# A change to a kernel

A Trainium2 kernel in raw Bass. Each change is traced through the code before it is run; then its result is given, and at the end why.

## The inputs

From the reference program:

~~~python
kernel_name = 'mk_adaln_ffn_d1_seqx_r2_c54201'
_drawn_inputs = setup_inputs
def setup_inputs(seed: int=0):
    np.random.seed(seed)
    _w = jnp.asarray
    def _rec_inputs():
        import jax
        import jax.numpy as jnp
        _rk = jax.random.key(seed)
        x = -0.000125 + 0.9999 * jax.random.normal(jax.random.fold_in(_rk, 1), (8, 512, 1024), jnp.float32)
        _lenS = 512 - jax.random.randint(jax.random.fold_in(_rk, 7), (8,), 0, max(1, 512 // 4) + 1, jnp.int32)
        _lenS2 = 512 - jax.random.randint(jax.random.fold_in(_rk, 8), (8,), 0, max(1, 512 // 4) + 1, jnp.int32)
        cond_2048 = 0.000782532 + 0.100527 * jax.random.normal(jax.random.fold_in(_rk, 11), (8, 1024), jnp.float32)
        return (x, cond_2048)
    x, cond_2048 = _rec_inputs()
    def _L0_cond_setup():
        import jax, jax.numpy as jnp
        import numpy as np
        key = jax.random.key(seed)
        k1, k2, k3 = jax.random.split(key, 3)
        B, L, D, K = (4, 2048, 1024, 4)
        x = jax.random.normal(k1, (B, L, D), dtype=jnp.float32)
        w = jax.random.normal(k2, (K, 1, D), dtype=jnp.float32) * 0.1
        b = jax.random.normal(k3, (D,), dtype=jnp.float32) * 0.1
        return {'x': x, 'w': w, 'b': b}
    _L0_cond_all = _L0_cond_setup()
    _L0_cond_in = {k: v for k, v in _L0_cond_all.items() if k in ('b',)}
    del _L0_cond_all
    def _L0_ffn_setup():
        import jax, jax.numpy as jnp
        import numpy as np
        B, S, H, E = (2, 2048, 1024, 8)
        key = jax.random.key(seed)
        k1, k2, k3 = jax.random.split(key, 3)
        x = jax.random.normal(k1, (B, S, H), dtype=jnp.float32)
        w_router = jax.random.normal(k2, (E, H), dtype=jnp.float32) * (1.0 / np.sqrt(H))
        w_experts = jax.random.normal(k3, (E, H, H), dtype=jnp.float32) * (1.0 / np.sqrt(H))
        return {'x': x, 'w_router': w_router, 'w_experts': w_experts}
    _L0_ffn_all = _L0_ffn_setup()
    _L0_ffn_in = {k: v for k, v in _L0_ffn_all.items() if k in ('w_router', 'w_experts')}
    del _L0_ffn_all
    return {'x': x, 'cond_2048': cond_2048, 'L0_cond_b': _L0_cond_in['b'], 'L0_ffn_w_router': _L0_ffn_in['w_router'], 'L0_ffn_w_experts': _L0_ffn_in['w_experts']}
def setup_inputs(seed=0):
    import zlib
    import numpy as np
    out = dict(_drawn_inputs(seed))
    spreads = {}
    factors = {}
    for name, (base, spread) in spreads.items():
        noise = np.random.default_rng([zlib.crc32(name.encode()), seed]).standard_normal(out[name].shape)
        drawn = base * np.exp(spread * noise) if base else spread * noise
        out[name] = jnp.asarray(drawn.astype(out[name].dtype))
    for name, factor in factors.items():
        out[name] = (out[name] * factor).astype(out[name].dtype)
    return out
~~~

## The kernel

This version passes the check below. Parts that the changes do not touch are left out, as marked.

~~~python
from contextlib import ExitStack
import numpy as np
import concourse.bass as bass
from concourse import mybir
ALU = mybir.AluOpType
ACT = mybir.ActivationFunctionType
AX = mybir.AxisListType
F32 = mybir.dt.float32
F32R = mybir.dt.float32r
BF16 = mybir.dt.bfloat16
I32 = mybir.dt.int32
U32 = mybir.dt.uint32
P = 128
BATCH, SEQ, H, TAPS, EXPERTS = 8, 512, 1024, 8, 8
TOKENS = BATCH * SEQ
HC = H // P
GROUP = 2
GROUPS = BATCH // GROUP
GT = GROUP * SEQ
TPG = GT // P
TILES = TOKENS // P
# ... lines 22 to 28 left out
N_PE = 5
N_DVE = HC - N_PE
# ... lines 31 to 33 left out
STEPS = SEQ // PHASES
X_LEN = GROUP * (SEQ + PHASES)
PE_UNITS = GROUPS * N_PE
DVE_UNITS = GROUPS * N_DVE
PE_RING = 3
DVE_RING = 4
# ... lines 40 to 47 stand in the diff
    order, done, marks = [], {}, 0
    for pair in range(0, DVE_UNITS, 2):
        last = {}
        for k in range(TAPS - 1):
            for m in (pair, pair + 1):
                order.append((m, k, last.get(m)))
                marks += 1 if k < TAPS - 2 else GROUP
                last[m] = marks
                done[m] = marks
    return order, done
TAP_ORDER, TAPS_DONE = tap_order()
# ... lines 59 to 64 stand in the diff
SLOTS = FIRST + ROUNDS * RING + 3
FILL = 8
FILL_PARTS = P // EXPERTS
C_IDENT = 0
C_CHANNEL = P
# ... lines 70 to 78 left out
C_SPLIT = C_PART + 1
C_SLOT = C_SPLIT + TILES
C_TOKEN = C_SLOT + SLOTS
# ... lines 82 to 85 left out
N_CONST = C_BIAS_V + N_PE * SUB
def constants(conv_w, conv_b, router):
# ... lines 88 to 101 left out
    c[:, C_SLOT:C_SLOT + SLOTS] = np.arange(SLOTS)
    tile = np.arange(TILES)
    c[:, C_TOKEN:C_TOKEN + TILES] = tile // TPG * GT + tile % TPG + PHASES * p[:, None]
    c[:, C_TAPS:C_BIAS] = conv_w[:, N_PE * P:].reshape(TAPS, N_DVE, P).transpose(2, 1, 0).reshape(P, -1)
    c[:, C_BIAS:C_ROUTER] = conv_b[N_PE * P:].reshape(N_DVE, P).transpose(1, 0)
    c[:, C_ROUTER:C_BIAS_V] = router[:, N_PE * P:].reshape(EXPERTS, N_DVE, P).transpose(2, 1, 0).reshape(P, -1)
# ... lines 108 to 111 left out
def lay_out_x(x):
    v = x.reshape(GROUPS, GROUP, SEQ, H)
    out = np.zeros((GROUPS, HC, P, X_LEN), x.dtype)
    by_phase = v[..., :N_PE * P].reshape(GROUPS, GROUP, STEPS, PHASES, N_PE, SUB, CH).transpose(0, 4, 3, 6, 5, 1, 2)
    a = out[:, :N_PE].reshape(GROUPS, N_PE, PHASES, CH, SUB, GROUP, STEPS + 1)
    a[..., 1:] = by_phase
    plain = v[..., N_PE * P:].reshape(GROUPS, GROUP, SEQ, N_DVE, P).transpose(0, 3, 4, 1, 2)
    b = out[:, N_PE:].reshape(GROUPS, N_DVE, P, GROUP, SEQ + PHASES)
    b[..., PHASES:] = plain
    return out
def lay_out_bands(w):
    out = np.zeros((PHASES, CH, N_PE, SUB, 2, PHASES), w.dtype)
    v = w[:, :N_PE * P].reshape(TAPS, N_PE, SUB, CH)
# ... lines 125 to 130 left out
    return out.reshape(P, N_PE, SUB, 2, PHASES)
# ... lines 132 to 136 left out
def by_channel(v):
    a = v[..., :N_PE * P].reshape(-1, N_PE, SUB, CH)
    return np.broadcast_to(a.transpose(3, 1, 2, 0), (PHASES, CH, N_PE, SUB, a.shape[0])).reshape(P, N_PE, SUB, a.shape[0])
def build(nc, x_t, x_rows, conv_v, conv_full, router_v, experts, consts, out):
    ctx = ExitStack()
    with ctx:
# ... lines 143 to 146 left out
        def sem(name):
            return ctx.enter_context(nc.semaphore(name))
# ... lines 149 to 166 left out
        bands = over("bands", [P, N_PE, SUB, 2, P], w_at + 14 * KB)
        router_d = over("router_d", [P, N_PE, SUB, PHASES * EXPERTS], w_at + 54 * KB)
        y_cols = [over(f"y_cols{k}", [P, HC, P], slot_at + 8 * KB + 4 * KB * k) for k in range(RING)]
        stage = [over("rows_even", [P, TPG, H], slot_at), over("rows_odd", [P, TPG, H], raw_at)]
        rows_last = over("rows_last", [P, TPG, H], x_at)
# ... lines 172 to 174 left out
        router_w = over("router_w", [P, N_PE, SUB, EXPERTS], raw_at + 5 * KB)
        cmp = over("cmp", [P, 3, SLOTS, EXPERTS], pre_at + 4 * GT)
        cst = sb("cst", [P, N_CONST])
        warm = sb("warm", [P, 2])
        before = sb("before", [P, 2 * P], BF16)
        token = sb("token", [P, TILES], I32)
        top = sb("top", [P, TPG])
        pick = sb("pick", [P, TPG, EXPERTS])
        chosen = sb("chosen", [P, TPG, EXPERTS], BF16)
        place = sb("place", [P, TPG + 1, EXPERTS])
        pos = sb("pos", [P, TPG])
        pos_i = sb("pos_i", [P, GROUPS, TPG], I32)
        at_i = sb("at_i", [P, 2, TPG], I32)
        id_pos = sb("id_pos", [P, GROUPS, TPG], I32)
        per = sb("per", [P, 12, EXPERTS])
        tab = sb("tab", [P, 3, SLOTS])
        one = sb("one", [P, 16])
        tab_i = sb("tab_i", [P, 3, SLOTS], I32)
        load_f = sb("load_f", [P, EXPERTS])
        load_i = sb("load_i", [P, EXPERTS], I32)
        one_i = sb("one_i", [P, 8], I32)
# ... lines 196 to 201 left out
        def const(at, n=EXPERTS):
            return cst[:, at:at + n]
        taps = const(C_TAPS, N_DVE * TAPS).rearrange("p (c k) -> p c k", c=N_DVE)
        bias = const(C_BIAS, N_DVE)
        router_p = const(C_ROUTER, N_DVE * EXPERTS).rearrange("p (c e) -> p c e", c=N_DVE)
        bias_v = const(C_BIAS_V, N_PE * SUB).rearrange("p (c s) -> p c s", c=N_PE)
# ... lines 208 to 213 left out
        def rows_of(g):
            return rows_last if g == LAST else stage[g % 2]
# ... lines 216 to 220 left out
        def logit_ps(g):
            return ps[:, 4 + g % 2, 0:TPG * EXPERTS]
        def rank_ps(g):
            return ps[:, 4 + g % 2, TPG * EXPERTS:(2 * TPG + 1) * EXPERTS].rearrange("p (t e) -> p t e", t=TPG + 1)
        band_in = sem("band_in")
        band_full = [sem(f"band_full{c}") for c in range(BUILT, N_PE)]
        router_in = sem("router_in")
        const_in = sem("const_in")
        count_in = sem("count_in")
# ... lines 230 to 232 left out
        router_ready = sem("router_ready")
        before_ready = sem("before_ready")
# ... lines 235 to 246 left out
        turned = sem("turned")
        turn_copied = sem("turn_copied")
        y_out = [sem(f"y_out{n}") for n in range(2)]
        id_out = sem("id_out")
        rest_out = sem("rest_out")
# ... lines 252 to 257 stand in the diff
        w_split = sem("w_split")
        y_got = [sem(f"y_got{k}") for k in range(RING)]
        ids_first_in = sem("ids_first_in")
        ids_in = sem("ids_in")
        idx_ready = sem("idx_ready")
        dma_allowed = sem("dma_allowed")
        x_got = [sem(f"x_got{k}") for k in range(RING)]
        y_blocks = sem("y_blocks")
# ... lines 266 to 278 left out
        def _(sp):
            def load_pe(n):
                if n >= PE_RING:
                    sp.wait_ge(conv_mm, n - PE_RING + 1)
                sp.dma_start(x_all[:, n % PE_RING, :], x_t[n // N_PE, n % N_PE]).then_inc(x_in[n % PE_RING], 16)
            def load_dve(m):
# ... lines 285 to 287 left out
                sp.dma_start(x_all[:, s, :], x_t[m // N_DVE, N_PE + m % N_DVE]).then_inc(x_in[s], 16)
# ... lines 289 to 306 left out
            load_pe(3)
            load_dve(3)
            sp.dma_start(count_f[:, :], consts[:, N_CONST:]).then_inc(count_in, 16)
            sp.wait_ge(no_token_ready, 1)
            sp.dma_start(id_sorted.rearrange("(p n) o -> p (n o)", p=P), no_token[:, :]).then_inc(no_token_out, 16)
# ... lines 312 to 318 stand in the diff
            sp.wait_ge(first_known, 1)
            sp.wait_ge(y_out[0], 2 * TPG * 16)
            sp.wait_ge(y_out[1], TPG * 16)
            load_first(0)
            load_first(1)
            sp.wait_ge(no_token_out, 16)
            e = sp.value_load(one_i[0:1, 0:1], min_val=0, max_val=EXPERTS - 1)
            for c in range(HC):
                load_raw(e, c)
            sp.wait_ge(id_out, LAST * TPG * 16)
# ... lines 329 to 332 left out
            sp.wait_ge(table_ready, 1)
            loads = sp.value_load(one_i[0:1, 1:2], min_val=0, max_val=EXPERTS - 1)
# ... lines 335 to 341 left out
        def _(act):
            def load_dve(m):
                act.dma_start(x_all[:, PE_RING + m, :], x_t[0, N_PE + m]).then_inc(x_in[PE_RING + m], 16)
# ... lines 345 to 350 left out
            def seed(m):
                c = m % N_DVE
                if m >= PRE_RING:
                    act.wait_ge(taps_done, TAPS_DONE[m - PRE_RING])
                act.wait_ge(x_in[PE_RING + m % DVE_RING], (m // DVE_RING + 1) * 16)
                nc.scalar.activation(y_pre[:, m % PRE_RING, :].rearrange("p (b t) -> p b t", b=GROUP),
                                     x_dve(m)[:, :, PHASES:], ACT.Identity, bias=bias[:, c:c + 1],
                                     scale=taps[:, c, ACT_TAP:ACT_TAP + 1]).then_inc(tap_seed, 1)
            def spread_router(j):
                return nc.scalar.activation(router_d[:, :, :, j * EXPERTS:(j + 1) * EXPERTS].rearrange("p c s e -> p (c s) e"),
                                            router_w[:, :, :, :].rearrange("p c s e -> p (c s) e"), ACT.Identity,
                                            scale=const(C_PHASE + j, 1))
            def copy_conv(g, c):
                n = g * N_PE + c
                if g:
                    act.wait_ge(logit_done, nth_turn(g - 1, c) + 1)
                act.wait_ge(conv_mm, n + 1)
                for q in range(SUB):
                    cp = nc.scalar.activation(y_tile(c, q), conv_ps(n, q), ACT.Identity,
                                              bias=bias_v[:, c, q:q + 1])
                cp.then_inc(conv_out, 1)
            def copy_rows(g, c):
# ... lines 373 to 378 stand in the diff
                    act.wait_ge(taps_done, TAPS_DONE[DVE_UNITS - 1])
                for h in range(2):
                    act.wait_ge(turned, n * 2 + h + 1)
                    if c < N_PE:
                        to = rows_of(g)[:, :, c * P + h * (P // 2):c * P + (h + 1) * (P // 2)].rearrange("p j (q i) -> p q j i", i=CH)
                        cp = nc.scalar.copy(to, turn_ps[h].rearrange("p (q j i) -> p q j i", q=SUB // 2, j=PHASES))
                    else:
                        cp = nc.scalar.copy(rows_of(g)[:, 4 * h:4 * h + 4, c * P:(c + 1) * P],
                                            turn_ps[h].rearrange("p (j n) -> p j n", j=TPG // 2))
                    cp.then_inc(turn_copied, 1)
            def high(n, c):
                act.wait_ge(raw_in[c], (n + 1) * 16)
                nc.scalar.copy(w_sb[:, c * H:(c + 1) * H], w_raw[:, c, :]).then_inc(w_hi, 1)
            def lead_row(t):
                return act.value_load(lead_i[0:1, t:t + 1], min_val=0, max_val=COLUMNS - 1)
            def slot_row(t):
                return act.value_load(tab_i[0:1, 0, bass.ds(t, 1)], min_val=0, max_val=COLUMNS - 1)
            def high_y(t, k):
                act.wait_ge(y_blocks, t + 1)
                nc.scalar.copy(ys[:, HI, k, :, :].rearrange("p c s -> p (c s)"),
                               y_cols[k][:, :, :].rearrange("p c s -> p (c s)")).then_inc(ys_hi, 1)
            def high_w(t):
                new = act.value_load(tab_i[0:1, 2, bass.ds(t, 1)], min_val=0, max_val=1)
                with act.If(new == 1):
                    nth = act.value_load(tab_i[0:1, 1, bass.ds(t, 1)], min_val=1, max_val=EXPERTS - 1)
                    for c in range(HC):
                        act.wait_ge(gemm_chunk, (t - 1) * HC + (c + 1))
                        high(nth, c)
            seed(0)
            seed(1)
# ... lines 409 to 411 left out
            sp_.then_inc(router_ready, 1)
            copy_conv(0, 0)
            seed(2)
            copy_conv(0, 1)
            copy_rows(0, 0)
            copy_conv(0, 2)
            copy_rows(0, 1)
            seed(3)
# ... lines 420 to 473 stand in the diff
            load_y(act, slot_row(FIRST + 1), (FIRST + 1) % RING)
# ... lines 475 to 480 stand in the diff
                    for k in range(RING):
                        t = i * RING + (FIRST + k)
                        high_y(t + 1, (FIRST + k + 1) % RING)
                        load_y(act, slot_row(t + 3), (FIRST + k + 1) % RING)
                        high_w(t + 1)
        @block.vector
        def _(dve):
            V = nc.vector
            V.memset(warm[:, :], 0.0).then_inc(warm_zero, 1)
            def band(c):
                return (bands[:, c, :, :, :].rearrange("p s a (j i) -> p (s a) j i", i=CH),
                        band_v[:, c, :, :, :].rearrange("p s a j -> p (s a) j").unsqueeze(3).to_broadcast([P, 2 * SUB, PHASES, CH]),
                        const(C_CHANNEL, CH).unsqueeze(1).unsqueeze(1).to_broadcast([P, 2 * SUB, PHASES, CH]))
# ... lines 494 to 497 left out
            def add_taps(n):
                for m, k, last in TAP_ORDER[at[0]:at[0] + n]:
                    c = m % N_DVE
                    if last is None:
                        dve.wait_ge(x_in[PE_RING + m % DVE_RING], (m // DVE_RING + 1) * 16)
                        dve.wait_ge(tap_seed, m + 1)
                    else:
                        dve.wait_ge(taps_done, last)
                    y = y_pre[:, m % PRE_RING, :].rearrange("p (b t) -> p b t", b=GROUP)
                    tap = taps[:, c, k:k + 1]
                    if k < TAPS - 2:
                        V.scalar_tensor_tensor(out=y, in0=x_dve(m)[:, :, k + 1:k + 1 + SEQ], scalar=tap, in1=y, op0=ALU.mult,
                                               op1=ALU.add).then_inc(taps_done, 1)
                        continue
                    if m >= N_DVE:
                        dve.wait_ge(logit_done, nth_turn(m // N_DVE - 1, N_PE + c) + 1)
                    for b in range(GROUP):
                        by_phase = y_all[:, N_PE + c, :].rearrange("p (j b t) -> p b t j", j=PHASES, b=GROUP)[:, b]
                        V.scalar_tensor_tensor(out=by_phase,
                                               in0=x_dve(m)[:, b, k + 1:k + 1 + SEQ].rearrange("p (t j) -> p t j", j=PHASES),
                                               scalar=tap, in1=y[:, b, :].rearrange("p (t j) -> p t j", j=PHASES),
                                               op0=ALU.mult, op1=ALU.add).then_inc(taps_done, 1)
                at[0] += n
            steps = [0]
            def step(ins):
                steps[0] += 1
                ins.then_inc(route_step, 1)
                dve.wait_ge(route_step, steps[0])
            def choose(g):
                logits = logit_ps(g).rearrange("p (t e) -> p t e", t=TPG)
                def per_token(a):
                    return a.unsqueeze(2).to_broadcast([P, TPG, EXPERTS])
                def per_tile(a):
                    return a.unsqueeze(1).to_broadcast([P, TPG, EXPERTS])
                dve.wait_ge(logit_done, (g + 1) * HC)
                step(V.tensor_reduce(top[:, :], logits, AX.X, ALU.max))
                step(V.tensor_tensor(pick[:, :, :], logits, per_token(top[:, :]), ALU.is_equal))
                step(V.tensor_tensor(pick[:, :, :], pick[:, :, :], per_tile(const(C_FIRST)), ALU.mult))
                step(V.tensor_reduce(top[:, :], pick[:, :, :], AX.X, ALU.max))
                step(V.tensor_scalar(top[:, :], top[:, :], 1.0, None, ALU.max))
                V.tensor_tensor(chosen[:, :, :], per_token(top[:, :]), per_tile(const(C_FIRST)), ALU.is_equal
                                ).then_inc(chosen_ready, 1)
            base = per[:, 0, :]
            def place_rows(g):
                dve.wait_ge(ranked, g + 1)
                dve.wait_ge(chosen_ready, g + 1)
                start = const(C_BASE) if g == 0 else base
                step(V.tensor_tensor(place[:, :, :], rank_ps(g), start.unsqueeze(1).to_broadcast([P, TPG + 1, EXPERTS]), ALU.add))
                step(V.tensor_tensor(pick[:, :, :], place[:, 0:TPG, :], chosen[:, :, :], ALU.mult))
                step(V.tensor_reduce(pos[:, :], pick[:, :, :], AX.X, ALU.add))
                step(V.tensor_copy(pos_i[:, g, :], pos[:, :]))
                step(V.tensor_scalar(at_i[:, 0, :], pos_i[:, g, :], P - 1, None, ALU.bitwise_and))
                step(V.tensor_scalar(at_i[:, 1, :], pos_i[:, g, :], P.bit_length() - 1, None, ALU.logical_shift_right))
                V.scalar_tensor_tensor(out=id_pos[:, g, :], in0=at_i[:, 0, :], scalar=float(COLUMNS), in1=at_i[:, 1, :],
                                       op0=ALU.mult, op1=ALU.add).then_inc(pos_ready, 1)
                step(V.tensor_copy(base, place[:, TPG, :]))
            count, lead, others, rest, start, n_of, flag, more, nth, tmp, tmp2 = (per[:, i, :] for i in range(1, 12))
            full_row = one[:, 5:6]
            def find_lead():
                step(V.tensor_tensor(count, base, const(C_BASE), ALU.subtract))
                step(V.tensor_reduce(one[:, 0:1], count, AX.X, ALU.max))
                step(V.scalar_tensor_tensor(out=tmp, in0=count, scalar=one[:, 0:1], in1=const(C_FIRST), op0=ALU.is_equal,
                                            op1=ALU.mult))
                step(V.tensor_reduce(one[:, 0:1], tmp, AX.X, ALU.max))
                step(V.tensor_scalar(lead, const(C_FIRST), one[:, 0:1], None, ALU.is_equal))
                step(V.tensor_scalar(one[:, 0:1], one[:, 0:1], -1.0, float(EXPERTS), ALU.mult, ALU.add))
                step(V.tensor_copy(one_i[:, 0:1], one[:, 0:1]))
                step(V.tensor_tensor(tmp, lead, const(C_ROW), ALU.mult))
                step(V.tensor_reduce(full_row, tmp, AX.X, ALU.add))
                V.tensor_scalar(lead_i[:, :], const(C_SLOT, FIRST), full_row, None, ALU.add).then_inc(first_known, 1)
            def count_slots():
                many = cmp[:, :, :, :].rearrange("p a s e -> p (a s e)")[:, 0:EXPERTS * TILES].rearrange("p (e t) -> p e t", e=EXPERTS)
                step(V.tensor_tensor(count, base, const(C_BASE), ALU.subtract))
                step(V.tensor_tensor(many, count.unsqueeze(2).to_broadcast([P, EXPERTS, TILES]),
                                     const(C_SPLIT, TILES).unsqueeze(1).to_broadcast([P, EXPERTS, TILES]), ALU.is_gt))
                step(V.tensor_reduce(n_of, many, AX.X, ALU.add))
            def find_rest():
                row, end, first_block = one[:, 8:9], one[:, 9:10], one[:, 10:11]
                far = float(2 * EXPERTS * TOKENS)
                step(V.tensor_tensor(tmp, base, const(C_OWN), ALU.mult))
                step(V.tensor_reduce(row, tmp, AX.X, ALU.add))
                step(V.scalar_tensor_tensor(out=tmp, in0=n_of, scalar=float(P), in1=const(C_BASE), op0=ALU.mult, op1=ALU.add))
                step(V.tensor_tensor(tmp, tmp, const(C_OWN), ALU.mult))
                step(V.tensor_reduce(end, tmp, AX.X, ALU.add))
                step(V.tensor_scalar(one[:, 11:12], row, float(FILL - 1), None, ALU.add))
# ... lines 583 to 585 left out
                step(V.tensor_scalar(one[:, 12:13], first_block, float(FILL), None, ALU.mult))
                step(V.tensor_tensor(row, row, const(C_PART, 1), ALU.add))
                step(V.tensor_tensor(one[:, 12:13], row, one[:, 12:13], ALU.is_ge))
                step(V.scalar_tensor_tensor(out=fill_i[:, 0:1], in0=one[:, 12:13], scalar=far, in1=row, op0=ALU.mult, op1=ALU.add))
                step(V.tensor_tensor(first_block, first_block, const(C_PART, 1), ALU.add))
# ... lines 591 to 600 stand in the diff
                step(V.tensor_reduce(one[:, 1:2], tmp, AX.X, ALU.add))
                step(V.tensor_tensor_scan(tmp, const(C_ONES), rest, 0.0, ALU.mult, ALU.add))
                step(V.tensor_tensor(one[:, 2:3], tmp[:, EXPERTS - 1:EXPERTS], one[:, 1:2], ALU.add))
                step(V.scalar_tensor_tensor(out=start, in0=tmp, scalar=one[:, 1:2], in1=rest, op0=ALU.add, op1=ALU.subtract))
                step(V.tensor_tensor(start, start, others, ALU.mult))
                step(V.scalar_tensor_tensor(out=flag, in0=n_of, scalar=0.0, in1=others, op0=ALU.is_gt, op1=ALU.mult))
# ... lines 607 to 625 stand in the diff
                                     more.unsqueeze(1).to_broadcast([P, EXPERTS, EXPERTS]), ALU.is_equal))
                step(V.tensor_tensor(into, into, tmp2.unsqueeze(1).to_broadcast([P, EXPERTS, EXPERTS]), ALU.mult))
                step(V.tensor_reduce(load_f[:, :], into, AX.X, ALU.add))
                step(V.tensor_copy(load_i[:, :], load_f[:, :]))
                step(V.tensor_scalar(one[:, 3:4], one[:, 2:3], -float(FIRST), None, ALU.add))
                step(V.tensor_scalar(one[:, 4:5], one[:, 3:4], -1.0, None, ALU.add))
# ... lines 632 to 638 stand in the diff
                                w_sb[:, c * H:(c + 1) * H].bitcast(F32), ALU.subtract).then_inc(w_split, 1)
            def turn_blocks(t, k, nth_of_ring):
                dve.wait_ge(y_got[k], nth_of_ring * 64)
                if not (isinstance(t, int) and t < RING):
                    dve.wait_ge(gemm_chunk, (t - 1) * HC)
                V.transpose(y_cols[k][:, :, :].rearrange("p m (t i) -> p t m i", t=4), y_blk[:, k, :, :, :]).then_inc(y_blocks, 1)
            def low_y(t, k):
                dve.wait_ge(ys_hi, t + 1)
                V.tensor_tensor(ys[:, LO, k, :, :].rearrange("p c s -> p (c s)"),
                                y_cols[k][:, :, :].rearrange("p c s -> p (c s)"),
                                ys[:, HI, k, :, :].rearrange("p c s -> p (c s)").bitcast(F32), ALU.subtract).then_inc(ys_lo, 1)
            def residual(t, k, nth_of_ring):
                dve.wait_ge(gemm_chunk, (t + 1) * HC)
                dve.wait_ge(x_got[k], nth_of_ring * 16)
                V.tensor_tensor(x_row[:, k, :], out_ps[k], x_row[:, k, :], ALU.add).then_inc(res_done, 1)
            def low_w(t):
                new = dve.value_load(tab_i[0:1, 2, bass.ds(t, 1)], min_val=0, max_val=1)
                with dve.If(new == 1):
                    nth_load = dve.value_load(tab_i[0:1, 1, bass.ds(t, 1)], min_val=1, max_val=EXPERTS - 1)
# ... lines 658 to 700 stand in the diff
            low_w(FIRST)
            last = dve.value_load(one_i[0:1, 3:4], min_val=0, max_val=ROUNDS - 1)
            full = dve.value_load(one_i[0:1, 5:6], min_val=0, max_val=ROUNDS)
            with dve.Fori(0, ROUNDS) as i:
                with dve.If(i < last + 1):
                    for k in range(RING):
                        t = i * RING + (FIRST + k)
                        r = (FIRST + k) % RING
                        turn_blocks(t + 1, (r + 1) % RING, i + ((FIRST + k + 1) // RING + 1))
                        residual(t - 1, (r + 1) % RING, i + ((FIRST + k - 1) // RING + 1))
                        low_y(t + 1, (r + 1) % RING)
# ... lines 712 to 715 left out
        def _(pe):
            def conv(g, c):
                n = g * N_PE + c
                if g == 0:
                    if c == 0:
                        pe.wait_ge(first_bands, 1)
                    elif c < BUILT:
                        pe.wait_ge(bands_ready, c)
                    else:
                        pe.wait_ge(band_full[c - BUILT], 16)
                pe.wait_ge(x_in[n % PE_RING], (n // PE_RING + 1) * 16)
                if n >= 2:
                    pe.wait_ge(conv_out, n - 1)
                for q in range(SUB):
                    for a in range(2):
                        mm = nc.tensor.matmul(conv_ps(n, q).rearrange("p (b t) -> p b t", b=GROUP), bands[:, c, q, a, :],
                                              x_pe(n)[:, q, :, 1 - a:1 - a + STEPS], start=(a == 0), stop=(a == 1),
                                              skip_group_check=True)
                mm.then_inc(conv_mm, 1)
            def wait_chunk(g, c):
                if c < N_PE:
                    pe.wait_ge(conv_out, g * N_PE + c + 1)
                else:
                    pe.wait_ge(taps_done, TAPS_DONE[dve_unit(g, c)])
            def logit(g, c, q):
                if c < N_PE:
# ... lines 742 to 752 stand in the diff
                        pe.wait_ge(turn_copied, n * 2 + h - 1)
                    for q in range(4):
                        tr = nc.tensor.transpose(turn_ps[h][:, q * P:(q + 1) * P], y_tile(c, 4 * h + q), ident)
                        if q == 3:
                            tr.then_inc(turned, 1)
                        mm = logit(g, c, 4 * h + q)
                mm.then_inc(logit_done, 1)
            def rank(g):
                pe.wait_ge(chosen_ready, g + 1)
                pe.wait_ge(before_ready, 1)
                nc.tensor.matmul(rank_ps(g)[:, 0:TPG, :], before[:, 0:P], chosen[:, :, :], start=True, stop=False,
                                 skip_group_check=True)
                for t in range(TPG):
                    mm = nc.tensor.matmul(rank_ps(g)[:, t + 1:, :], before[:, P:],
                                          chosen[:, t, :].unsqueeze(1).to_broadcast([P, TPG - t, EXPERTS]),
# ... lines 768 to 794 stand in the diff
                if not (isinstance(t, int) and t < RING):
                    pe.wait_ge(res_done, t - 1)
                for c in range(HC):
                    if nth is None:
                        pe.wait_ge(w_split, c + 1)
# ... lines 800 to 808 left out
                    if nth is None and c == 1:
                        rank(LAST)
            def load_of(t):
                return pe.value_load(tab_i[0:1, 1, bass.ds(t, 1)], min_val=0, max_val=EXPERTS - 1)
# ... lines 813 to 816 left out
            pe.wait_ge(table_ready, 1)
            last = pe.value_load(one_i[0:1, 3:4], min_val=0, max_val=ROUNDS - 1)
            full = pe.value_load(one_i[0:1, 5:6], min_val=0, max_val=ROUNDS)
# ... lines 820 to 825 left out
        def _(pool):
# ... lines 827 to 837 left out
            for c in range(1, BUILT):
                G.tensor_tensor(bands[:, c, :, :, :].rearrange("p s a (j i) -> p (s a) j i", i=CH),
                                band_v[:, c, :, :, :].rearrange("p s a j -> p (s a) j").unsqueeze(3).to_broadcast(
                                    [P, 2 * SUB, PHASES, CH]),
                                const(C_CHANNEL, CH).unsqueeze(1).unsqueeze(1).to_broadcast([P, 2 * SUB, PHASES, CH]),
                                ALU.mult).then_inc(bands_ready, 1)
            G.memset(no_token[:, :], NO_TOKEN).then_inc(no_token_ready, 1)
            G.tensor_copy(token[:, :], const(C_TOKEN, TILES)).then_inc(token_ready, 1)
            pool.wait_ge(count_in, 16)
            G.tensor_copy(before[:, :], count_f[:, :]).then_inc(before_ready, 1)
            def at(ap):
                return bass.IndirectOffsetOnAxis(ap=ap.bitcast(U32), axis=0)
            def scatter_y(g):
# ... lines 851 to 853 left out
                for j in range(TPG):
                    G.indirect_dma_start(y_sorted, at(pos_i[:, g, j:j + 1]), rows_of(g)[:, j, :], None, bounds_check=last_row,
                                         oob_is_err=False).then_inc(y_out[g % 2], 16)
            def scatter_ids(g):
                if g == 0:
                    pool.wait_ge(token_ready, 1)
                    pool.wait_ge(no_token_out, 16)
                    pool.sem_inc(dma_allowed, 1)
                for j in range(TPG):
                    n = g * TPG + j
                    G.indirect_dma_start(id_sorted, at(id_pos[:, g, j:j + 1]), token[:, n:n + 1], None, bounds_check=last_id,
                                         oob_is_err=False).then_inc(id_out, 16)
# ... lines 866 to 873 left out
            def gather_x(k, index):
                pool.sem_inc(dma_allowed, 1)
                G.indirect_dma_start(x_row[:, k, :], None, x_rows, at(index), bounds_check=last_token,
                                     oob_is_err=False).then_inc(x_got[k], 16)
            def scatter(t, k, index):
                pool.wait_ge(res_done, t + 1)
                pool.sem_inc(dma_allowed, 1)
                G.indirect_dma_start(out, at(index), x_row[:, k, :], None, bounds_check=last_token,
                                     oob_is_err=False).then_inc(row_out[k], 16)
            def look_up(t, k, looked):
                row = pool.value_load(tab_i[0:1, 0, bass.ds(t, 1)], min_val=0, max_val=COLUMNS - 1)
                G.tensor_copy(idx[:, k:k + 1], ids_all[:, bass.ds(row, 1)]).then_inc(idx_ready, 1)
                pool.wait_ge(idx_ready, looked)
            for g in range(LAST):
                scatter_y(g)
                scatter_ids(g)
            pool.wait_ge(ids_first_in, 16)
            pool.wait_ge(y_out[0], 2 * TPG * 16)
            gather_x(0, ids_first[:, 0:1])
# ... lines 893 to 902 stand in the diff
            pool.wait_ge(table_ready, 1)
            pool.wait_ge(ids_in, 16)
            pool.wait_ge(row_out[1], 16)
            look_up(FIRST, FIRST % RING, 1)
            gather_x(FIRST % RING, idx[:, FIRST % RING:FIRST % RING + 1])
            scatter(2, 0, ids_first[:, 2:3])
            last = pool.value_load(one_i[0:1, 3:4], min_val=0, max_val=ROUNDS - 1)
            full = pool.value_load(one_i[0:1, 5:6], min_val=0, max_val=ROUNDS)
# ... lines 911 to 951 left out
~~~

## The check

Each version is built for the chip and then run in the instruction-level simulator with its race detector on. The run must end, and the outputs must be finite and agree with the reference within bounds. A version can fail by a data race, a semaphore race, a deadlock, NaN or inf, wrong values, a read of memory that it has not written, or a refusal by the build. The simulator fills memory that was never written with NaN and refuses most reads of bytes that still belong to an earlier tile.

## Change 1, to the kernel above

~~~diff
--- before.py
+++ after.py
@@ -40,8 +40,9 @@
 PRE_RING = 3
 BUILT = 2
 ACT_TAP = TAPS - 1
+TURN_ORDER = (0, 1, 2, 5, 3, 4, 6, 7)
 def nth_turn(g, c):
-    return g * HC + c
+    return g * HC + TURN_ORDER.index(c)
 def dve_unit(g, c):
     return g * N_DVE + c - N_PE
 def tap_order():
@@ -59,6 +60,7 @@
 PAIR = 2 * (TAPS - 1)
 LAST = GROUPS - 1
 FIRST = LAST * GT // EXPERTS // P
+EARLY = 8
 MOST_SLOTS = (TOKENS + EXPERTS * (P - 1)) // P
 RING = 2
 ROUNDS = -(-(MOST_SLOTS - FIRST) // RING)
@@ -252,6 +254,7 @@
         route_step = sem("route_step")
         first_known = sem("first_known")
         fill_ready = sem("fill_ready")
+        first_table = sem("first_table")
         table_ready = sem("table_ready")
         raw_in = [sem(f"raw_in{c}") for c in range(HC)]
         w_hi = sem("w_hi")
@@ -312,7 +315,7 @@
             m = DVE_RING
             for n in range(PE_RING + 1, PE_UNITS):
                 load_pe(n)
-                if n in (5, 7, 11, 14):
+                if n in (6, 8, 11, 13):
                     load_dve(m)
                     load_dve(m + 1)
                     m += 2
@@ -373,6 +376,7 @@
                 n = nth_turn(g, c)
                 if g == 1 and n == g * HC:
                     act.wait_ge(no_token_out, 16)
+                    act.wait_ge(before_ready, 1)
                 if g == 2 and n == g * HC:
                     act.wait_ge(y_out[0], TPG * 16)
                 if g == LAST and n == g * HC:
@@ -420,54 +424,60 @@
             copy_conv(0, 3)
             seed(4)
             copy_rows(0, 2)
+            copy_rows(0, 5)
             copy_conv(0, 4)
-            for c in range(3, HC - 1):
-                copy_rows(0, c)
+            copy_rows(0, 3)
+            copy_conv(1, 0)
+            copy_rows(0, 4)
             seed(5)
-            copy_rows(0, HC - 1)
+            copy_rows(0, 6)
             seed(6)
-            copy_conv(1, 0)
             copy_conv(1, 1)
+            copy_rows(0, 7)
             copy_rows(1, 0)
             copy_conv(1, 2)
             copy_rows(1, 1)
             copy_conv(1, 3)
+            seed(7)
             copy_rows(1, 2)
-            seed(7)
+            seed(8)
+            copy_rows(1, 5)
             copy_conv(1, 4)
-            seed(8)
-            for c in range(3, HC):
-                copy_rows(1, c)
+            copy_rows(1, 3)
             copy_conv(2, 0)
+            copy_rows(1, 4)
+            copy_rows(1, 6)
+            seed(9)
             copy_conv(2, 1)
-            seed(9)
+            seed(10)
+            copy_rows(1, 7)
             copy_rows(2, 0)
-            seed(10)
             copy_conv(2, 2)
             copy_rows(2, 1)
             copy_conv(2, 3)
             copy_rows(2, 2)
+            copy_rows(2, 5)
+            seed(11)
             copy_conv(2, 4)
-            copy_rows(2, 3)
-            copy_rows(2, 4)
-            seed(11)
-            for c in range(N_PE, HC):
+            for c in TURN_ORDER[4:]:
                 copy_rows(2, c)
             for c in range(N_PE):
                 copy_conv(LAST, c)
-            copy_rows(LAST, 0)
-            copy_rows(LAST, 1)
-            for c in range(2, HC):
+            for c in TURN_ORDER[:6]:
                 copy_rows(LAST, c)
-                high(0, c - 2)
+            high(0, 0)
             high_y(0, 0)
-            high(0, HC - 2)
-            high(0, HC - 1)
-            act.wait_ge(y_blocks, 1)
+            copy_rows(LAST, TURN_ORDER[6])
+            high(0, 1)
+            copy_rows(LAST, TURN_ORDER[7])
+            for c in range(2, 5):
+                high(0, c)
             load_y(act, lead_row(2), 0)
+            for c in range(5, HC):
+                high(0, c)
             high_y(1, 1)
             high_y(2, 0)
-            act.wait_ge(table_ready, 1)
+            act.wait_ge(first_table, 1)
             act.wait_ge(y_out[1], 2 * TPG * 16)
             act.wait_ge(rest_out, 32)
             load_y(act, slot_row(FIRST), FIRST % RING)
@@ -475,6 +485,7 @@
             high_y(FIRST, FIRST % RING)
             load_y(act, slot_row(FIRST + 2), (FIRST + 2) % RING)
             high_w(FIRST)
+            act.wait_ge(table_ready, 1)
             last = act.value_load(one_i[0:1, 3:4], min_val=0, max_val=ROUNDS - 1)
             with act.Fori(0, ROUNDS) as i:
                 with act.If(i < last + 1):
@@ -591,10 +602,7 @@
                 step(V.scalar_tensor_tensor(out=end, in0=first_block, scalar=float(FILL), in1=end, op0=ALU.mult, op1=ALU.is_ge))
                 V.scalar_tensor_tensor(out=fill_i[:, 1:2], in0=end, scalar=far, in1=first_block, op0=ALU.mult, op1=ALU.add
                                        ).then_inc(fill_ready, 1)
-            def slot_table():
-                def per_slot(a):
-                    return a.unsqueeze(1).to_broadcast([P, SLOTS, EXPERTS])
-                nths = const(C_SLOT, SLOTS).unsqueeze(2).to_broadcast([P, SLOTS, EXPERTS])
+            def order_experts():
                 step(V.tensor_scalar(others, lead, -1.0, 1.0, ALU.mult, ALU.add))
                 step(V.tensor_tensor(rest, n_of, others, ALU.mult))
                 step(V.tensor_tensor(tmp, n_of, rest, ALU.subtract))
@@ -607,19 +615,27 @@
                 step(V.tensor_tensor_scan(more, const(C_ONES), flag, 0.0, ALU.mult, ALU.add))
                 step(V.tensor_tensor(nth, more, others, ALU.mult))
                 step(V.tensor_scalar(tmp, const(C_ROW), full_row, None, ALU.subtract))
-                late, inside, val = (cmp[:, i, :, :] for i in range(3))
+            def slot_table(a, b, ready):
+                n = b - a
+                def per_slot(v):
+                    return v.unsqueeze(1).to_broadcast([P, n, EXPERTS])
+                nths = const(C_SLOT + a, n).unsqueeze(2).to_broadcast([P, n, EXPERTS])
+                late, inside, val = (cmp[:, i, 0:n, :] for i in range(3))
                 step(V.tensor_tensor(late, nths, per_slot(start), ALU.subtract))
                 step(V.tensor_tensor(inside, late, per_slot(n_of), ALU.is_lt))
                 step(V.scalar_tensor_tensor(out=inside, in0=late, scalar=0.0, in1=inside, op0=ALU.is_ge, op1=ALU.mult))
                 step(V.tensor_tensor(val, late, per_slot(tmp), ALU.add))
                 step(V.tensor_tensor(val, val, inside, ALU.mult))
-                step(V.tensor_reduce(tab[:, 0, :], val, AX.X, ALU.add))
-                step(V.tensor_scalar(tab[:, 0, :], tab[:, 0, :], full_row, None, ALU.add))
+                step(V.tensor_reduce(tab[:, 0, a:b], val, AX.X, ALU.add))
+                step(V.tensor_scalar(tab[:, 0, a:b], tab[:, 0, a:b], full_row, None, ALU.add))
                 step(V.tensor_tensor(val, inside, per_slot(nth), ALU.mult))
-                step(V.tensor_reduce(tab[:, 1, :], val, AX.X, ALU.add))
+                step(V.tensor_reduce(tab[:, 1, a:b], val, AX.X, ALU.add))
                 step(V.scalar_tensor_tensor(out=val, in0=late, scalar=0.0, in1=per_slot(flag), op0=ALU.is_equal, op1=ALU.mult))
-                step(V.tensor_reduce(tab[:, 2, :], val, AX.X, ALU.add))
-                step(V.tensor_copy(tab_i[:, :, :], tab[:, :, :]))
+                step(V.tensor_reduce(tab[:, 2, a:b], val, AX.X, ALU.add))
+                if a == 0:
+                    V.tensor_copy(tab_i[:, :, a:b], tab[:, :, a:b]).then_inc(ready, 1)
+                    return
+                step(V.tensor_copy(tab_i[:, :, a:b], tab[:, :, a:b]))
                 into = cmp[:, 0, 0:EXPERTS, :]
                 step(V.tensor_tensor(tmp2, flag, const(C_EXPERT), ALU.mult))
                 step(V.tensor_tensor(into, const(C_NTH).unsqueeze(2).to_broadcast([P, EXPERTS, EXPERTS]),
@@ -632,7 +648,7 @@
                 step(V.tensor_copy(one_i[:, 6:8], one[:, 3:5]))
                 step(V.tensor_scalar(one_i[:, 5:6], one_i[:, 6:7], RING.bit_length() - 1, None, ALU.logical_shift_right))
                 step(V.tensor_scalar(one_i[:, 3:4], one_i[:, 7:8], RING.bit_length() - 1, None, ALU.logical_shift_right))
-                V.tensor_copy(one_i[:, 1:2], more[:, EXPERTS - 1:EXPERTS]).then_inc(table_ready, 1)
+                V.tensor_copy(one_i[:, 1:2], more[:, EXPERTS - 1:EXPERTS]).then_inc(ready, 1)
             def low(n, c):
                 dve.wait_ge(w_hi, n * HC + (c + 1))
                 V.tensor_tensor(w_sb[:, (HC + c) * H:(HC + c + 1) * H], w_raw[:, c, :],
@@ -658,43 +674,45 @@
                     for c in range(HC):
                         low(nth_load, c)
             add_taps(2 * PAIR)
-            add_taps(4)
+            add_taps(5)
             choose(0)
             add_taps(3)
             place_rows(0)
-            add_taps(PAIR - 7)
-            add_taps(12)
+            add_taps(PAIR - 8)
+            add_taps(PAIR)
+            add_taps(3)
             choose(1)
+            add_taps(3)
+            place_rows(1)
+            add_taps(PAIR - 6)
+            add_taps(8)
+            choose(2)
             add_taps(2)
-            place_rows(1)
-            add_taps(PAIR)
-            add_taps(7)
-            choose(2)
-            add_taps(3)
             place_rows(2)
             find_lead()
             add_taps(PAIR - 10)
             assert at[0] == len(TAP_ORDER)
+            turn_blocks(0, 0, 1)
+            turn_blocks(1, 1, 1)
             dve.wait_ge(conv_mm, PE_UNITS)
             low(0, 0)
-            turn_blocks(0, 0, 1)
+            low_y(0, 0)
             low(0, 1)
-            turn_blocks(1, 1, 1)
-            low_y(0, 0)
-            low(0, 2)
             choose(LAST)
-            low(0, 3)
-            low(0, 4)
+            for c in range(2, 5):
+                low(0, c)
             place_rows(LAST)
             for c in range(5, HC):
                 low(0, c)
             low_y(1, 1)
             count_slots()
             find_rest()
-            slot_table()
             turn_blocks(2, 0, 2)
             residual(0, 0, 1)
             low_y(2, 0)
+            order_experts()
+            slot_table(0, EARLY, first_table)
+            slot_table(EARLY, SLOTS, table_ready)
             turn_blocks(FIRST, FIRST % RING, FIRST // RING + 1)
             residual(1, 1, 1)
             low_y(FIRST, FIRST % RING)
@@ -742,11 +760,11 @@
                     return nc.tensor.matmul(logit_ps(g), y_tile(c, q), router_d[:, c, q, :], start=(c == 0 and q == 0),
                                             stop=False, skip_group_check=True)
                 return nc.tensor.matmul(logit_ps(g)[:, q * EXPERTS:(q + 1) * EXPERTS], y_tile(c, q), router_p[:, c - N_PE, :],
-                                        start=False, stop=(c == HC - 1 and q == TPG - 1), skip_group_check=True)
+                                        start=False, stop=(c == TURN_ORDER[-1] and q == TPG - 1), skip_group_check=True)
             def turn_and_logits(g, c):
                 n = nth_turn(g, c)
                 wait_chunk(g, c)
-                if c == 0 and g > 1:
+                if c == TURN_ORDER[0] and g > 1:
                     pe.wait_ge(pos_ready, g - 1)
                 for h in range(2):
                     if n:
@@ -768,27 +786,32 @@
                                           start=False, stop=(t == TPG - 1), skip_group_check=True)
                 mm.then_inc(ranked, 1)
             pe.wait_ge(const_in, 16)
+            conv(0, 0)
+            conv(0, 1)
+            pe.wait_ge(router_ready, 1)
             for g in range(LAST):
-                conv(g, 0)
-                conv(g, 1)
+                turn_and_logits(g, 0)
                 if g:
                     rank(g - 1)
-                else:
-                    pe.wait_ge(router_ready, 1)
-                turn_and_logits(g, 0)
                 conv(g, 2)
                 turn_and_logits(g, 1)
                 conv(g, 3)
                 turn_and_logits(g, 2)
+                turn_and_logits(g, 5)
                 conv(g, 4)
-                for c in range(3, HC):
-                    turn_and_logits(g, c)
+                turn_and_logits(g, 3)
+                if g + 1 < LAST:
+                    conv(g + 1, 0)
+                turn_and_logits(g, 4)
+                turn_and_logits(g, 6)
+                if g + 1 < LAST:
+                    conv(g + 1, 1)
+                turn_and_logits(g, 7)
             conv(LAST, 0)
-            conv(LAST, 1)
             rank(LAST - 1)
-            for c in range(2, N_PE):
+            for c in range(1, N_PE):
                 conv(LAST, c)
-            for c in range(HC):
+            for c in TURN_ORDER:
                 turn_and_logits(LAST, c)
             def gemm(t, k, nth):
                 pe.wait_ge(ys_lo, t + 1)
@@ -893,10 +916,10 @@
             gather_x(1, ids_first[:, 1:2])
             scatter_y(LAST)
             fill_rest()
+            scatter_ids(LAST)
             scatter(0, 0, ids_first[:, 0:1])
             pool.wait_ge(row_out[0], 16)
             gather_x(0, ids_first[:, 2:3])
-            scatter_ids(LAST)
             scatter(1, 1, ids_first[:, 1:2])
             pool.wait_ge(id_out, GROUPS * TPG * 16)
             G.dma_start(ids_all[:, :], id_sorted.rearrange("(p n) o -> p (n o)", p=P)).then_inc(ids_in, 16)
~~~

### Trace

1. The hunks, in diff order.
- `TURN_ORDER = (0,1,2,5,3,4,6,7)`; `nth_turn` becomes the index in it.
- `EARLY = 8`; new semaphore `first_table`.
- sp: `load_dve` pairs follow n = 6, 8, 11, 13.
- ACT: `before_ready` wait at the first copy of group 1; new order of seeds, conv copies and row copies. At the end `high_y(0,0)` is earlier, `y_blocks` wait removed, `load_y(lead_row(2),0)` earlier, `first_table` replaces `table_ready`, which is waited later.
- DVE: table split into `order_experts` and two `slot_table` calls; taps, `turn_blocks`, lows and `residual(0)` reordered.
- PE: stop flag, first-turn test, order of conv, rank and turn.
- Pool: `scatter_ids(LAST)` before `scatter(0)`.

2. Numbers. HC 8, N_PE 5, N_DVE 3, 12 DVE units, 14 entries and 16 marks per pair. TAPS_DONE for units 0..11 is 14, 16, 30, 32, 46, 48, 62, 64, 78, 80, 94, 96. Taps added: 28+5+3+6+14+3+3+8+8+2+4 = 84, which meets the assert.

3. Do ACT and PE turn in the same order? PE group 0: 0,1,2,5,3,4,6,7. ACT group 0: 0,1,2,5,3,4,6,7. Groups 1 and 2 match (group 2 ends with `TURN_ORDER[4:]`), and LAST is `[:6]`, `[6]`, `[7]`. PE turn n waits `turn_copied >= 2n+h-1`, the previous copy of the same half. Both engines count 0..31 in step.

4. Deadlock, group 0. PE: conv00, conv01, t0, conv02 (conv_out 1), t1, conv03 (2), t2, t5 (taps 14), conv04 (3), t3 (conv_out 4), conv10 (n=5, conv_out 4), t4 (5), t6 (taps 16), conv11 (n=6, conv_out 5), t7 (taps 30). ACT reaches seed4 after copy_conv(0,3), hence conv_mm 4. sp's load_pe(6) needs exactly conv_mm 4, then load_dve(4) follows. seed5 needs taps 30, and unit 2's last tap has no logit wait. seed6 needs taps 32: unit 3 waits `logit_done >= nth_turn(0,5)+1 = 4`, met by t5. Its x comes after load_pe(8), conv_mm 6 = conv(1,0), already copied. The guard inside `load_dve` is left out. On the printed waits the group advances.

5. Group 1, middle trip. t(1,0) needs conv_out 6 (copy_conv(1,0)) and the copy of turn 7. rank(0) needs `chosen_ready` 1: DVE is at entry 33, using seeds 4 and 5, with logit 8. seed7 needs 46: unit 4 waits logit nth_turn(0,6)+1 = 7, after place_rows(0), whose rank is issued. seed8 needs 48, with x after load_pe(11), conv_mm 9 = conv(1,3), copied just before. conv20 (n=10) needs conv_out 9. seed9 needs 62: unit 6 waits logit 12, which t(1,5) gives. seed10 needs 64: unit 7 waits logit 15, given by t(1,6), and x follows load_pe(13), conv_mm 11 = conv(2,0). choose(1) sits after entry 59, using seeds 8 and 9, which precede copy_rows(1,7). No cycle.

6. Group 2 and LAST. rank(1) needs choose(1), logit 16, done. seed11 needs 78: unit 8 waits logit 16. choose(2) is at entry 78, using seeds 10 and 11, and needs logit 24; t(2,7) needs taps 78, while 80 marks exist at entry 70. rank(2) follows conv30 (conv_out 14). Units 9 to 11 wait logits 20, 23, 24. Taps reach 96 without any group 3 turn, so copy_rows(LAST,0) can start. It ends freely.

7. Could moving rank behind turn (g,0) spoil PSUM? logit(g) is bank 4+g%2, rank(g-1) the other bank. The start flag of rank(g-1) clears only its own 2 KiB bank, whose logits were already read before `chosen_ready`. Reuse of a bank by group g waits `pos_ready` g-1, which follows place_rows(g-2)'s PSUM read. Group g's bits are set by c=0, q=0 over all 64 columns, so chunk 5 arriving fourth accumulates. The Trainium skill's PSUM page gives this zero region rule, and the accumulate rule agrees.

8. What did the old rank position give group 1's copies? It carried `before_ready` into `turned`. Now t(1,0) runs first, and rows_odd at `raw_at` may lie on count_f. The line `act.wait_ge(before_ready, 1)` restores the order. router_w at `raw_at + 5 KB` is read by ACT before `router_ready`, and t(0,0) waits for that.

9. Overlays at the end. DVE `turn_blocks(0)` and `(1)` now precede `wait_ge(conv_mm, PE_UNITS)`. They write y_cols at slot_at + 8..16 KB, under rows_even; y_got follows sp's `y_out[0] >= 2*TPG*16`, so scatter_y(2) has read it. low(0,0) writes w_at + 32 KB, inside bands, still after the conv_mm wait. low(0,5) touches 52..56 KB, and router_d starts at 54; it stays after choose(LAST), logit 32. `high` writes come no earlier relative to the turns. high_y(0,0) now runs before turns 6 and 7 of LAST. The address of `ys` is left out; if it lay on y_all this would race. The printed lines do not show it.

10. Removed `act.wait_ge(y_blocks, 1)`: load_y into slot 0 must follow turn_blocks(0). `high_y(0,0)` waits `y_blocks, t + 1` = 1 earlier on ACT, and that also carries first_known and y_out. Covered.

11. DVE against ACT at the end. low_y(0,0) needs ys_hi 1, after high(0,0) and row copies that need no DVE work. low(0,1) needs copy_rows(LAST,6), also free. rank(LAST) needs w_split 2, present. low(0,2..4) match ACT's highs. turn_blocks(2) needs y_got[0] 128 and gemm_chunk 8; all w_split are done. low_y(2,0) needs high_y(2,0), before `first_table`. No cycle.

12. Split table. SLOTS = 3+36+3 = 42. The first call fills 0..7, the second 8..41. ACT before table_ready reads slots 3, 4, 5 and row entries of slot 3, all below 8. The second call writes `tab_i[:, :, 8:42]`, disjoint bytes. `tmp`, `start`, `flag`, `nth` stay intact between calls; tmp2 and more change only afterwards. Every cmp operation is stepped. The early copy is unstepped; is DVE's own low_w(3) load ordered? turn_blocks(3) waits y_got[1] 128, from ACT's slot_row(3) load issued after `first_table`. Ordered. ACT's one_i read follows `table_ready`; PE and pool keep theirs.

13. high_w(3) may need raw_in from sp, which waits table_ready; DVE raises that without ACT's further help. It cannot hang there.

14. Pool: could scatter_ids(LAST) feed sp's `id_out` 384 wait? Pool has already waited `ids_first_in`, which follows it. The full id_out wait still follows all scatters. residual(0) does not depend on those ids, so scatter(0) comes later harmlessly.

15. Weighing. The traced waits close in every group and no count is off. The riskiest new access is ACT reading tab_i while later slots are written, closed by the 0:8 / 8:42 split and `first_table`. The left-out place of `ys` is the remaining risk. The forecast is a pass.

Verdict before the run: it passes the check (chance of passing: 84 in 100).

### Result

The version passed the check. It also gave the right result on a Trainium2 chip.

## Why change 1 passed

A near version failed with a data race:

~~~text
RaceCondition: Single-core race (core 0)
WRITE(rows_odd_54) without proper synchronization with prior op READ(count_f_56) which is Pool instruction #9, but this WRITE is only synchronized with Pool instructions through #7.
Prior Instruction I-3361 :  PL TensorCopy wait:S[count_in]>=16 out=[dt.bfloat16@before_set:[[256, 128], [1, 256]]] in=[dt.float32@count_f_56_set:[[256, 128], [1, 256]]]  update:S[before_ready]++1
Current Instruction I-480 : ACT TensorCopy wait:S[turned]>=17 out=[dt.float32@rows_odd_54_set:[[8192, 128], [16, 4], [1024, 8], [1, 16]]] in=[dt.float32@ps_set+3072:[[4096, 128], [1, 512]]]  update:S[turn_copied]++1
~~~

From that version to this one:

~~~diff
--- before.py
+++ after.py
@@ -377,4 +377,5 @@
                 if g == 1 and n == g * HC:
                     act.wait_ge(no_token_out, 16)
+                    act.wait_ge(before_ready, 1)
                 if g == 2 and n == g * HC:
                     act.wait_ge(y_out[0], TPG * 16)
@@ -911,4 +912,5 @@
                 scatter_ids(g)
             pool.wait_ge(ids_first_in, 16)
+            pool.wait_ge(y_out[0], 2 * TPG * 16)
             gather_x(0, ids_first[:, 0:1])
             gather_x(1, ids_first[:, 1:2])
~~~

The easiest place to break was ACT's first row copy of group 1, which writes `rows_odd` at `raw_at`. The message shows that Pool reads `count_f` for `G.tensor_copy(before[:, :], count_f[:, :])` from memory that this copy overwrites.

In the kernel before the change, PE issued `rank(0)`, with its `pe.wait_ge(before_ready, 1)`, ahead of `turn_and_logits(1, 0)`. A `turned` value of 17 therefore also implied that Pool's copy had completed. Change 1 issues `turn_and_logits(g, 0)` first and `rank(g - 1)` after it. Turn 8, half 0, then raises `turned` to 8*2+0+1 = 17 with no link to Pool's copy.

For this pair the near version lacked the direct wait. It also lacked Pool's `pool.wait_ge(y_out[0], 2 * TPG * 16)` before `gather_x(0, ...)`, which comes later on Pool than the read of `count_f` and does not bear on this message. Its message names ACT's write waiting `S[turned]>=17` against the Pool read that updates `before_ready`, and says that the write was ordered with Pool only through #7, while the read is #9. Here `act.wait_ge(before_ready, 1)` precedes the group's first copy and orders all later ones on ACT.

The deciding rule comes from the message and the code: a write over another buffer's bytes needs a wait chain from each reader of those bytes on another engine. PE's new order does not hurt PSUM, because `rank_ps(g - 1)` and `logit_ps(g)` lie in different banks and a start flag clears only its own 2 KiB bank, as the Trainium skill's PSUM page states.

The trace in hindsight. The forecast was right. Step 8 decided it: it named the lost `before_ready` order, the possible overlap of `rows_odd` with `count_f`, and the line that restores the order. The near run confirms that overlap, which step 8 could only call possible.

One clause of step 12 is false, without harm: `more` does not change after the two calls, since the printed lines only read it once `order_experts` has written it. The recounts hold: 84 tap entries, `TAPS_DONE` ending at 94 and 96, 42 slots, 384 for `id_out`, and the logit waits 20, 23 and 24.

Step 9 left the address of `ys` open and step 4 the guard inside `load_dve`, both in left-out lines; the clean run settles both for the simulator's check. Step 14 also leaned on the unprinted load behind `ids_first_in`.

To carry over. When a matmul group that carries a semaphore wait is moved behind another instruction on PE, list every engine that relied on that wait through a later PE increment, above all writers of overlaid buffers, and check that each has its own wait or another wait chain.
